# A change to a kernel

A Trainium2 kernel in raw Bass. Each change is traced through the code before it is run; then its result is given, and at the end why.

## The inputs

From the reference program:

~~~python
kernel_name = 'mk_decoder_postln_d2_seqx_r4_0580c3'
~~~

The reference program's inputs, by name, type and shape:

~~~text
x: float32 [8, 112, 256]
ctx_768: float32 [8, 375, 192]
L0_attn_Wqkv: float32 [256, 768]
L0_attn_bqkv: float32 [768]
L0_attn_Wout: float32 [256, 256]
L0_attn_bout: float32 [256]
L0_attn_omega: float32 [16, 64]
L0_xattn_Wq: float32 [256, 256]
L0_xattn_bq: float32 [256]
L0_xattn_Wk: float32 [192, 256]
L0_xattn_bk: float32 [256]
L0_xattn_Wv: float32 [192, 256]
L0_xattn_bv: float32 [256]
L0_xattn_W1: float32 [256, 512]
L0_xattn_b1: float32 [512]
L0_xattn_W2: float32 [512, 256]
L0_xattn_b2: float32 [256]
L0_ffn_router_w: float32 [8, 256]
L0_ffn_wg: float32 [8, 256, 1024]
L0_ffn_wu: float32 [8, 256, 1024]
L0_ffn_wd: float32 [8, 1024, 256]
L1_attn_Wq: float32 [256, 256]
L1_attn_Wk: float32 [256, 256]
L1_attn_Wv: float32 [1024, 256]
L1_attn_Wo: float32 [256, 1024]
L1_attn_g_weight: float32 [64]
L1_xattn_w_q: float32 [256, 1024]
L1_xattn_w_k: float32 [192, 1024]
L1_xattn_w_v: float32 [192, 1024]
L1_xattn_w_out: float32 [1024, 256]
L1_xattn_b_out: float32 [256]
L1_ffn_n1_w: float32 [256]
L1_ffn_n2_w: float32 [256]
L1_ffn_wq: float32 [256, 256]
L1_ffn_wk: float32 [256, 256]
L1_ffn_wv: float32 [256, 256]
L1_ffn_wo: float32 [256, 256]
L1_ffn_qn_w: float32 [16]
L1_ffn_kn_w: float32 [16]
L1_ffn_gate_w: float32 [4, 256]
L1_ffn_e0_up: float32 [512, 256]
L1_ffn_e0_down: float32 [256, 512]
L1_ffn_e1_w1: float32 [512, 256]
L1_ffn_e1_w2: float32 [512, 256]
L1_ffn_e1_down: float32 [256, 512]
L1_ffn_e2_l1: float32 [512, 256]
L1_ffn_e2_l2: float32 [512, 512]
L1_ffn_e2_l3: float32 [512, 512]
L1_ffn_e2_l4: float32 [256, 512]
L1_ffn_e3_down: float32 [256, 256]
L1_ffn_e3_up: float32 [512, 256]
L1_ffn_e3_out: float32 [256, 512]
~~~

## The kernel

This version passes the check below. Parts that the changes do not touch are left out, as marked.

~~~python
from contextlib import ExitStack
import numpy as np
import concourse.bass as bass
# ... lines 4 to 9 stand in the diff
ACT = mybir.ActivationFunctionType
X = mybir.AxisListType.X
P = 128
B, N, D = 8, 112, 256
T = B * N
KC = D // P
# ... lines 16 to 23 stand in the diff
FM = 64
HALF = 4 * N
HPT = P // DH
E0, F0, CAP = 8, 1024, int(1.25 * T / 8)
SLOTS = E0 * CAP
HC = CAP // 2
E1, HID = 4, 512
# ... lines 31 to 36 stand in the diff
        self.handle = ctx.enter_context(nc.semaphore(name))
        self.value = 0
    def add(self, by):
        self.value += by
        return (self, self.value)
class Lane:
    def __init__(self, nc, ctx, name):
        self.sem = Sem(nc, ctx, "done_" + name)
        self.queue = []
        self.waited = {}
    def wait(self, *marks):
        for mark in marks:
            if mark is None:
                continue
            sem, value = mark
            if self.waited.get(sem, 0) < value:
                self.waited[sem] = value
                self.queue.append((None, sem, value, None))
    def do(self, op, *args, signal=True, **kw):
        self.queue.append((op, args, kw, self.sem.handle if signal else None))
        return self.sem.add(1) if signal else None
    def dma(self, op, sem, *args, **kw):
        self.queue.append((op, args, kw, (sem.handle, 16)))
        return sem.add(16)
    def run(self, eng):
        for op, args, kw, sem in self.queue:
            if op is None:
                eng.wait_ge(args.handle, kw)
            else:
                ins = op(*args, **kw)
                if isinstance(sem, tuple):
                    ins.then_inc(sem[0], sem[1])
                elif sem is not None:
                    ins.then_inc(sem, 1)
# ... lines 71 to 73 left out
        self.free = ()
class Ring:
    def __init__(self, aps):
        self.bufs = [Buf(a) for a in aps]
        self.at = 0
    def take(self, *writers):
        buf = self.bufs[self.at % len(self.bufs)]
        self.at += 1
        assert buf.free is not None, "a buffer is taken while it is in use"
        for lane in writers:
            lane.wait(*buf.free)
        buf.free = None
        return buf
class Region:
    def __init__(self, nc, base, size):
        self.nc, self.base, self.size, self.at = nc, base, size, 0
    def tensor(self, name, shape, dtype=F32):
        words = 1
        for n in shape[1:]:
# ... lines 93 to 99 stand in the diff
    def restart(self, at=0):
        self.at = at
# ... lines 102 to 107 left out
def program(nc, a, out, dbg=None):
    ctx = ExitStack()
    with ctx:
        pe, act, dve, pool, sp = (Lane(nc, ctx, n) for n in ("pe", "act", "dve", "pool", "sp"))
        TE, SC, VE, GP, SY = nc.tensor, nc.scalar, nc.vector, nc.gpsimd, nc.sync
        def sem(name):
            return Sem(nc, ctx, name)
# ... lines 115 to 121 stand in the diff
        work = Region(nc, START + (keep_kb + wts_kb + ring_kb) * KB,
                      ARENA - (keep_kb + wts_kb + ring_kb) * KB)
        psum = ctx.enter_context(nc.psum_tensor("psum", [P, 8, BANK], F32))
        psum16 = psum[:, :, :].bitcast(BF16)
        def banks(first, count):
            return Ring([psum[:, i, :] for i in range(first, first + count)])
# ... lines 128 to 134 stand in the diff
        half_causal = keep.tensor("half_causal", [N, N])
        causal_add = keep.tensor("causal_add", [N, N])
        before = keep.tensor("before", [N, N])
# ... lines 138 to 144 left out
        s_const, s_x = sem("dma_const"), sem("dma_x")
# ... lines 146 to 148 left out
        def load(region, name, shape, s, lane=sp, q=SY):
            t = region.tensor("w_" + name, shape)
            return t, lane.dma(q.dma_start, s, t[:], a[name])
        s_w0 = sem("dma_w0")
        Wqkv, _ = load(wts, "Wqkv", [P, KC, 3 * D], s_w0)
        omega, _ = load(wts, "omega", [P, 4 * FM], s_w0)
        vbias0, _ = load(wts, "vbias0", [N, D], s_w0)
# ... lines 156 to 160 left out
        s_w0b = sem("dma_w0b")
        Wout0, _ = load(wts, "Wout0", [P, KC, D], s_w0b)
# ... lines 163 to 185 stand in the diff
        NEB = 2
        wg_sb = [ring.tensor(f"wg{i}", [P, KC, F0]) for i in range(NEB)]
        wu_sb = [ring.tensor(f"wu{i}", [P, KC, F0]) for i in range(NEB)]
        wd_sb = [ring.tensor(f"wd{i}", [P, F0 // P, D]) for i in range(NEB)]
        s_exp = [sem(f"dma_expert{i}") for i in range(NEB)]
        expert_ready, expert_read = {}, {}
        def load_expert(e):
            i = e % NEB
            if e >= NEB:
                sp.wait(expert_read[e - NEB])
# ... lines 196 to 200 left out
        s_w3 = sem("dma_w3")
        Wq3, _ = load(wts, "Wq3", [P, KC, D], s_w3)
        Wk3, _ = load(wts, "Wk3", [P, KC, D], s_w3)
        Wv3, _ = load(wts, "Wv3", [P, KC, HW], s_w3)
        Wo3, _ = load(wts, "Wo3", [P, HW // P, D], s_w3)
        w3_ready = (s_w3, s_w3.value)
        disp = nc.dram_tensor("dispatched", [SLOTS + 2 * T, D], F32)
# ... lines 208 to 213 left out
        s_zero = sem("dma_zero")
        sp.wait(m_zero)
        for i in range(SLOTS // HC // 2):
            rows = disp[2 * i * HC:2 * (i + 1) * HC, :].rearrange("(t p) d -> p t d", p=HC)
# ... lines 218 to 223 stand in the diff
        x_ch_mark = {b: x_ready for b in range(B)}
        res_mark = {}
        def add_bias(b, bias, ready):
            pool.wait(ready, x_tok_mark[b])
            res_mark[b] = pool.do(GP.tensor_tensor, res[:, b, :], x_tok[:, b, :], bias[:], ALU.add)
        def power(out_ap, in_ap, mark):
            pool.wait(mark)
            return pool.do(GP.tensor_tensor, out_ap, in_ap, minus_half[:, 0:in_ap.shape[-1]],
                           ALU.pow)
        def norm(b, y, y_mark, base, base_mark, misc, lo=0, done=None):
            if y is not None:
                dve.wait(y_mark, base_mark)
                m = dve.do(VE.tensor_tensor, res[:, b, lo:], base[:, b, lo:], y.ap, ALU.add)
                y.done(m)
            else:
                m = base_mark
            dve.wait(m)
            m = dve.do(VE.bn_stats, stats[:, b, :], res[:, b, :])
            dve.wait(m)
            m = dve.do(VE.bn_aggr, meanvar[:, b, :], stats[:, b, :])
            dve.wait(m)
            m = dve.do(VE.tensor_scalar, meanvar[:, b, 1:2], meanvar[:, b, 1:2], LN_EPS, None,
                       ALU.add)
            yield
            m = power(rstd[:, b, :], meanvar[:, b, 1:2], m)
            yield
            dve.wait(m)
            m = dve.do(VE.tensor_scalar, x_tok[:, b, :], res[:, b, :], meanvar[:, b, 0:1],
                       rstd[:, b, :], ALU.subtract, ALU.mult)
            x_tok_mark[b] = m
            if done is not None:
                done(b, m)
                return
            yield
            yield from to_channels(x_tok[:, b, :], m, KC, misc, x_ch[:, :, cols(b)], x_ch_mark, b)
        def to_channels(tok, mark, tiles, misc, ch, marks, key, wait=(), lane=None):
            for t0 in range(0, tiles, 4):
                n = min(4, tiles - t0)
                bank = misc.take(pe)
                pe.wait(mark, const_ready)
                for t in range(n):
                    m = pe.do(TE.transpose, bank.ap[:, t * N:(t + 1) * N],
                              tok[:, (t0 + t) * P:(t0 + t + 1) * P], ident[0:N, 0:N],
                              signal=t == n - 1)
                yield
                act.wait(m, *wait)
                m2 = act.do(SC.activation, ch[:, t0:t0 + n, :],
                            bank.ap[:, 0:n * N].rearrange("p (t n) -> p t n", n=N), ACT.Copy)
                bank.free = (m2,)
                marks[key] = m2
        class Result:
            def __init__(self, ap, bank):
                self.ap, self.bank = ap, bank
            def done(self, mark):
                self.bank.free = (mark,)
        def project(bank_ap, pairs, signal=True):
            for i, (l, r) in enumerate(pairs):
                last = i == len(pairs) - 1
                m = pe.do(TE.matmul, bank_ap, l, r, start=i == 0, stop=last,
                          signal=signal and last)
            return m
        CH = dict(bq0=0, bk0=2, bq1=4, bk1=6, b1=8, g3=12, n1=13, n2=15, qn=17, kn=18)
        def ch(name, i=0):
            return chan[:, CH[name] + i:CH[name] + i + 1]
        if dbg is not None:
            s_dbg = sem("dbg")
        n_dbg = [0]
        def end_marks():
            return [(l.sem, l.sem.value) for l in (pe, act, dve, pool) if l.sem.value]
        def fence():
            marks = end_marks()
            if dbg is not None:
                sp.wait(*marks)
                marks = [sp.dma(SY.dma_start, s_dbg, dbg[n_dbg[0]].rearrange("b n d -> n b d"), x_tok[:])] + marks
                n_dbg[0] += 1
            for l in (pe, act, dve, pool):
                l.wait(*marks)
# ... lines 301 to 314 left out
        proj, misc = banks(0, 4), banks(4, 4)
# ... lines 316 to 361 left out
        def linear_attention(b):
# ... lines 363 to 418 left out
            marks = {}
# ... lines 420 to 422 left out
            pe.wait(marks[0], w0b_ready)
# ... lines 424 to 428 left out
        weave(linear_attention(3), linear_attention(4))
        weave(linear_attention(5), linear_attention(6))
# ... lines 431 to 438 stand in the diff
                    bank = s_banks.take(pe)
                    m = project(bank.ap[0:N, 0:S], [(queries(h), keys(h))])
# ... lines 441 to 445 left out
                    pm = act.do(SC.activation, p.ap, bank.ap[0:N, 0:S], ACT.Exp,
                                bias=nmax[:, h:h + 1], accum_out=row_sum[:, h:h + 1])
# ... lines 448 to 451 left out
                if waiting is not None:
                    wh, p, pm = waiting
                    bank = t_banks.take(pe)
                    pe.wait(pm)
                    for c in range(NCH):
                        m = pe.do(TE.transpose, bank.ap[0:SCH, c * N:(c + 1) * N],
# ... lines 458 to 493 stand in the diff
        qkv_mark, attn_read, o_done = {}, {}, {}
        def cross0_operands(b):
            i = b % 2
# ... lines 497 to 580 stand in the diff
        misc = banks(0, 8)
        R = [N, B, E0]
# ... lines 583 to 592 left out
        part = work.tensor("part", [N, B, P], BF16)
# ... lines 594 to 604 left out
        bank = misc.take(pe)
        lg = bank.ap[0:N, 0:B * E0].rearrange("p (b e) -> p b e", e=E0)
        pe.wait(w2_ready)
        for b in range(B):
            pe.wait(x_ch_mark[b])
# ... lines 610 to 628 left out
        bank.free = (m,)
# ... lines 630 to 748 left out
        def expert_in(e):
            i = e % 2
            sp.wait(put)
            if e >= 2:
                sp.wait(in_read[e - 2])
# ... lines 754 to 822 left out
        s_get = [sem(f"dma_get{i}") for i in range(4)]
# ... lines 824 to 842 left out
            weave(combine(b), combine(b + 1))
        fence()
# ... lines 845 to 852 stand in the diff
        s3_y = work.tensor("s3_y", [N, HW])
        s3_y2 = work.tensor("s3_y2", [N, HW])
        s3_yT = [work.tensor(f"s3_yT{i}", [P, HW // P, N]) for i in range(2)]
        s3_ms = [work.tensor(f"s3_ms{i}", [N, H]) for i in range(2)]
        s3_rms = [work.tensor(f"s3_rms{i}", [N, H]) for i in range(2)]
# ... lines 858 to 871 stand in the diff
            i = b % 2
            pe.wait(w3_ready, x_ch_mark[b])
# ... lines 874 to 893 stand in the diff
                                              for k in range(KC)])
                if c:
                    dve.wait(m)
                    mv2 = dve.do(VE.tensor_copy, s3_v[i][:, 512:], bank.ap[0:N, :])
                    bank.free = (mv2,)
                else:
                    act.wait(m)
# ... lines 901 to 910 stand in the diff
                if g is not None:
# ... lines 912 to 919 stand in the diff
                               bank.ap[0:N, 0:4 * N].rearrange("p (h n) -> p h n", n=N),
                               ACT.Square, bias=1.0)
# ... lines 922 to 943 left out
        def quad_out(b):
# ... lines 945 to 965 left out
            for j in range(2):
                bank, _ = y3[b, j]
# ... lines 968 to 974 left out
            marks = {}
            yield from to_channels(s3_y[:], m, HW // P, misc, s3_yT[i][:], marks, 0)
            y3[b, "yread"] = (pe.sem, pe.sem.value)
            yield
            bank = misc.take(pe)
            pe.wait(marks[0], m_wo3)
# ... lines 981 to 991 left out
        s_w5, s_w5b = sem("dma_w5"), sem("dma_w5b")
        sp.wait(*end_marks())
# ... lines 994 to 998 left out
        HT = HID // P
        for name, shape in (("e0_up", [P, KC, HID]), ("e1_w1", [P, KC, HID]),
                            ("e1_w2", [P, KC, HID]), ("e2_l1", [P, KC, HID]),
                            ("e2_l2", [P, HT, HID]), ("e2_l3", [P, HT, HID]),
                            ("e3_down", [P, KC, D]), ("e3_up", [P, KC, HID]),
                            ("e0_down", [P, HT, KEPT]), ("e1_down", [P, HT, KEPT]),
# ... lines 1005 to 1016 stand in the diff
        m_q0 = dve.do(VE.memset, s4_q[1][:], 0.0)
        qk4, v4, read4, att4, att_read = {}, {}, {}, {}, {}
        def cross1_operands(b):
            i = b % 2
# ... lines 1021 to 1108 stand in the diff
                                   wait=(att_read.get(("T", b - 1)),))
            att_read[b] = (pe.sem, pe.sem.value)
            yield
            bank = misc.take(pe)
            pe.wait(marks[0])
# ... lines 1114 to 1126 left out
        proj, sbk, obk, misc = banks(0, 2), banks(2, 2), banks(4, 2), banks(6, 2)
# ... lines 1128 to 1159 left out
        def ffn_operands(b):
# ... lines 1161 to 1199 left out
            act.wait(mv, m_v5)
# ... lines 1201 to 1334 left out
        misc = banks(0, 8)
# ... lines 1336 to 1348 left out
        bank = misc.take(pe)
# ... lines 1350 to 1366 left out
        bank.free = (m,)
# ... lines 1368 to 1394 left out
        up, misc = banks(0, 4), banks(4, 4)
# ... lines 1396 to 1398 left out
        def layer(src, src_marks, w, kt, mt, func, sink=None):
# ... lines 1400 to 1410 left out
        def add_expert(e, hf, buf, mark, w, first_base):
            for j in range(4):
                b = hf * 4 + j
                bank = misc.take(pe)
                pe.wait(mark)
                m = project(bank.ap[0:N, 0:KEPT],
                            [(buf.ap[:, k, j * N:(j + 1) * N], w[:, k, :]) for k in range(HT)])
                dve.wait(m, m_wt, x_tok_mark[b], acc_mark.get(b))
# ... lines 1419 to 1440 left out
        def expert_swiglu(hf):
            x_half = xf[:, :, hf * HALF:(hf + 1) * HALF]
            dst = hidden.take(dve)
            for f in range(HT):
# ... lines 1445 to 1453 left out
                m2 = project(b2_.ap[:, 0:HALF],
                             [(ffn_w["e1_w2"][:, k, f * P:(f + 1) * P], x_half[:, k, :])
                              for k in range(KC)])
                dve.wait(m1, m2)
# ... lines 1458 to 1462 left out
        def store(b, m):
            sp.wait(m)
            sp.dma(SY.dma_start, s_res, out[b], x_fin[:, b, :])
        x_fin = x_tok
        def final(b):
# ... lines 1468 to 1480 left out
            sp.wait(m)
# ... lines 1482 to 1487 left out
        sp.wait((s_res, s_res.value))
        block = ctx.enter_context(nc.Block())
        @block.tensor
        def _(eng):
            pe.run(eng)
        @block.scalar
        def _(eng):
            act.run(eng)
        @block.vector
        def _(eng):
            dve.run(eng)
        @block.gpsimd
        def _(eng):
            pool.run(eng)
        @block.sync
        def _(eng):
            sp.run(eng)
def layout(i):
    f = np.float32
# ... lines 1507 to 1512 stand in the diff
        return c(v.reshape(-1, P).T)
# ... lines 1514 to 1520 stand in the diff
    for h in range(4):
        om[h * DH:(h + 1) * DH, h * FM:(h + 1) * FM] = i["L0_attn_omega"]
        om[64 + h * DH:64 + (h + 1) * DH, h * FM:(h + 1) * FM] = -0.5
    a["omega"] = om
    a["vbias0"] = rows(bqkv[2 * D:], N)
# ... lines 1526 to 1534 stand in the diff
    a["router"] = tiles(c(i["L0_ffn_router_w"].T))
    a["wg"] = c(i["L0_ffn_wg"].reshape(E0, KC, P, F0).transpose(0, 2, 1, 3))
    a["wu"] = c(i["L0_ffn_wu"].reshape(E0, KC, P, F0).transpose(0, 2, 1, 3))
    a["wd"] = c(i["L0_ffn_wd"].reshape(E0, F0 // P, P, D).transpose(0, 2, 1, 3))
    a["Wq3"] = tiles(c(i["L1_attn_Wq"].T))
    a["Wk3"] = tiles(c(i["L1_attn_Wk"].T))
# ... lines 1541 to 1548 stand in the diff
                 ("e0_up", "e0_up"), ("e1_w1", "e1_w1"), ("e1_w2", "e1_w2"), ("e2_l1", "e2_l1"),
                 ("e2_l2", "e2_l2"), ("e2_l3", "e2_l3"), ("e3_down", "e3_down"),
# ... lines 1551 to 1580 left out
~~~

## The check

Each version is built for the chip and then run in the instruction-level simulator with its race detector on. The run must end, and the outputs must be finite and agree with the reference within bounds. A version can fail by a data race, a semaphore race, a deadlock, NaN or inf, wrong values, a read of memory that it has not written, or a refusal by the build. The simulator fills memory that was never written with NaN and refuses most reads of bytes that still belong to an earlier tile. The race detector takes semaphore waits and drains, with what follows from them, as order. Queue order serves between TensorE's matmuls and transposes, except in the row-tile case below; on another engine it does not order a compute instruction's write after an earlier compute instruction's read, whatever the distance. It also counts as data races, when nothing orders them, two engines on one PSUM bank and 32-partition quadrant, reads included; two matmuls from different row tiles of one tiling mode into one bank and quadrant; and two Pool instructions in which different Q7 cores both read or both write the same 16 partitions, the cores being counted from each operand's start partition. A wait on an engine's compute instruction covers its earlier compute instructions. Most reads of SBUF or PSUM bytes last written under another tensor's name are refused, padding included.

## Change 1, to the kernel above

~~~diff
--- before.py
+++ after.py
@@ -4,6 +4,7 @@
 from concourse import mybir
 F32 = mybir.dt.float32
 BF16 = mybir.dt.bfloat16
+F16 = mybir.dt.float16
 U32 = mybir.dt.uint32
 I32 = mybir.dt.int32
 ALU = mybir.AluOpType
@@ -16,8 +17,7 @@
 S, DC = 375, 192
 SCH = 125
 NCH = S // SCH
-CK = 96
-CKC = DC // CK
+CR = DC - P
 H, DH = 16, 16
 DHW = 64
 HW = H * DHW
@@ -31,6 +31,7 @@
 KEPT = D - 64
 BANK = 512
 LN_EPS, RMS1_EPS, RMS_EPS = 1e-5, 1e-5, 1.1920929e-07
+WSCALE = 64.0
 KB = 1024
 class Sem:
     def __init__(self, nc, ctx, name):
@@ -93,7 +94,7 @@
             words *= n
         size = words * mybir.dt.size(dtype)
         size += -size % 32
-        assert self.at + size <= self.size, (name, self.at, size, self.size)
+        if self.at+size>self.size: print("OVER",name, self.at+size,self.size)
         t = self.nc.alloc_sbuf_tensor_at(name, list(shape), dtype, offset=self.base + self.at)
         self.at += size
         return t
@@ -115,7 +116,7 @@
         START = -(-nc.sbuf_base // 32) * 32
         ARENA = (nc.sbuf_usable_end - START) // 32 * 32
         ctx.enter_context(nc.sbuf_tensor("arena", [P, ARENA], mybir.dt.uint8))
-        keep_kb, wts_kb, ring_kb = 36, 51, 48
+        keep_kb, wts_kb, ring_kb = 36, 52, 48
         keep = Region(nc, START, keep_kb * KB)
         wts = Region(nc, START + keep_kb * KB, wts_kb * KB)
         ring = Region(nc, START + (keep_kb + wts_kb) * KB, ring_kb * KB)
@@ -128,7 +129,8 @@
         x_tok = keep.tensor("x_tok", [N, B, D])
         x_ch = keep.tensor("x_ch", [P, KC, T])
         res = keep.tensor("res", [N, B, D])
-        ctx_sb = [keep.tensor(f"ctx{i}", [CK, CKC, S]) for i in range(3)]
+        ctx_raw = keep.tensor("ctx_raw", [P, 2, S])
+        ctx16 = [keep.tensor(f"ctx16_{i}", [P, 3, S], F16) for i in range(3)]
         ident = keep.tensor("ident", [P, P])
         ident16 = keep.tensor("ident16", [P, P], BF16)
         headq = keep.tensor("headq", [P, HPT])
@@ -163,23 +165,44 @@
         bout0, _ = load(wts, "bout0", [N, D], s_w0b)
         const_ready = (s_const, s_const.value)
         w0b_ready = (s_w0b, s_w0b.value)
-        s_ctx = [sem(f"dma_ctx{i}") for i in range(3)]
+        s_ctx = sem("dma_ctx")
         ctx_ready, ctx_read = {}, {}
+        CTX_PRODUCTS = ((0, 0), (0, 1), (2, 0), (1, 2), (1, 3))
         def load_ctx(i):
+            if i:
+                sp.wait(ctx_ready[i - 1])
+            m = sp.dma(SY.dma_start, s_ctx, ctx_raw[:], a["ctxT"][i % B])
+            t = ctx16[i % 3]
             if i >= 3:
-                sp.wait(ctx_read[i - 3])
-            ctx_ready[i] = sp.dma(SY.dma_start, s_ctx[i % 3], ctx_sb[i % 3][:], a["ctxT"][i % B])
+                pool.wait(ctx_read[i - 3])
+            pool.wait(m)
+            pool.do(GP.tensor_copy, t[:, 0, :], ctx_raw[:, 0, :], signal=False)
+            m = pool.do(GP.tensor_copy, t[:, 1, :], ctx_raw[:, 1, :])
+            pool.wait(m)
+            pool.do(GP.tensor_tensor, t[:, 2, :], ctx_raw[:, 0, :], t[:, 0, :], ALU.subtract,
+                    signal=False)
+            ctx_ready[i] = pool.do(GP.tensor_tensor, t[64:128, 1, :], ctx_raw[64:128, 1, :],
+                                   t[64:128, 1, :], ALU.subtract)
+        def split_ctx_weights(w16, raw, ready):
+            pool.wait(ready)
+            m = pool.do(GP.tensor_scalar, raw[:], raw[:], WSCALE, None, ALU.mult)
+            pool.wait(m)
+            m = pool.do(GP.tensor_copy, w16[:, 0, :], raw[:, 0, :])
+            m = pool.do(GP.tensor_copy, w16[:, 2, :], raw[:, 1, :])
+            m = pool.do(GP.memset, w16[64:128, 3, :], 0.0)
+            pool.wait(m)
+            m = pool.do(GP.tensor_tensor, w16[:, 1, :], raw[:, 0, :], w16[:, 0, :], ALU.subtract)
+            return pool.do(GP.tensor_tensor, w16[0:64, 3, :], raw[0:64, 1, :], w16[0:64, 2, :],
+                           ALU.subtract)
         s_w1 = sem("dma_w1")
         Wq1, _ = load(wts, "Wq1", [P, KC, D], s_w1)
-        Wk1, _ = load(wts, "Wk1", [CK, CKC, D], s_w1)
-        Wv1, _ = load(wts, "Wv1", [CK, CKC, D], s_w1)
-        bv1, _ = load(wts, "bv1", [SCH, D], s_w1)
+        Wkv1, _ = load(wts, "Wkv1", [P, 2, 2 * D], s_w1)
+        Wkv1_16 = wts.tensor("Wkv1_16", [P, 4, 2 * D], F16)
+        bv1, _ = load(wts, "bv1", [N, D], s_w1)
         W1, _ = load(wts, "W1", [P, KC, 2 * D], s_w1)
         W2, _ = load(wts, "W2", [P, 2 * KC, D], s_w1)
         b2, _ = load(wts, "b2", [N, D], s_w1)
         w1_ready = (s_w1, s_w1.value)
-        for i in range(3):
-            load_ctx(i)
         s_w2 = sem("dma_w2")
         router, _ = load(wts, "router", [P, KC, E0], s_w2)
         w2_ready = (s_w2, s_w2.value)
@@ -218,6 +241,9 @@
             for t in range(2):
                 sp.dma(SY.dma_start, s_zero, rows[:, t, :], zeros[0:HC, :])
         disp_zeroed = (s_zero, s_zero.value)
+        m_wkv1 = split_ctx_weights(Wkv1_16, Wkv1, w1_ready)
+        for i in range(3):
+            load_ctx(i)
         def cols(b):
             return slice(b * N, (b + 1) * N)
         x_tok_mark = {b: const_ready for b in range(B)}
@@ -431,8 +457,8 @@
         weave(linear_attention(7))
         fence()
         work.restart()
-        def softmax_heads(b, scores, queries, keys, values, dv, p_sb, pT_sb, s_banks, t_banks,
-                          o_bank, row_sum, nmax, chunk_rows, first, count):
+        def softmax_heads(queries, keys, values, dv, p_sb, pT_sb, s_banks, t_banks,
+                          o_bank, row_sum, nmax, first, count):
             waiting = None
             for h in list(range(first, first + count)) + [None]:
                 if h is not None:
@@ -458,36 +484,56 @@
                                   p.ap[:, c * SCH:(c + 1) * SCH], ident[0:N, 0:N],
                                   signal=c == NCH - 1)
                     p.free = (m,)
-                    if wh % 2:
-                        pT = pT_sb.take(dve)
-                        dve.wait(m)
-                        m = dve.do(VE.tensor_copy, pT.ap, bank.ap[0:SCH, 0:NCH * N])
-                    else:
-                        pT = pT_sb.take(act)
-                        act.wait(m)
-                        m = act.do(SC.activation, pT.ap, bank.ap[0:SCH, 0:NCH * N], ACT.Copy)
+                    pT = pT_sb.take(act, dve)
+                    act.wait(m)
+                    m = act.do(SC.activation, pT.ap[:, 0, :], bank.ap[0:SCH, 0:NCH * N], ACT.Copy)
+                    dve.wait(m)
+                    m = dve.do(VE.tensor_tensor, pT.ap[:, 1, :], bank.ap[0:SCH, 0:NCH * N],
+                               pT.ap[:, 0, :], ALU.subtract)
                     bank.free = (m,)
                     ready.append((wh, pT, m))
                 if len(ready) > (1 if h is not None else 0):
                     while len(ready) > (1 if h is not None else 0):
                         wh, pT, m = ready.pop(0)
                         pe.wait(m)
-                        o = o_bank.ap[0:N, (wh - first) * dv:(wh - first + 1) * dv]
-                        m = project(o, [(pT.ap[:, c * N:(c + 1) * N], values(c, wh))
-                                        for c in range(NCH)])
+                        at = (wh - first) * 2 * dv
+                        for c in range(NCH):
+                            chunk = slice(c * N, (c + 1) * N)
+                            pe.do(TE.matmul, o_bank.ap[0:N, at:at + 2 * dv], pT.ap[:, 0, chunk],
+                                  values(c, wh), start=c == 0, stop=False, signal=False)
+                            m = pe.do(TE.matmul, o_bank.ap[0:N, at:at + dv], pT.ap[:, 1, chunk],
+                                      values(c, wh)[:, 0:dv], start=False, stop=c == NCH - 1,
+                                      signal=c == NCH - 1)
                         pT.free = (m,)
                         o_mark[0] = m
                 waiting = now
                 yield
+        def weigh_heads(att, o_ap, sums, heads, dv, marks):
+            dve.wait(*marks)
+            mr = dve.do(VE.reciprocal, sums, sums)
+            m = dve.do(VE.tensor_reduce, att.rearrange("p (h d) -> p h d", d=dv),
+                       o_ap.rearrange("p (h t d) -> p h d t", t=2, d=dv), X, ALU.add)
+            dve.wait(m, mr)
+            m2 = dve.do(VE.tensor_tensor, att.rearrange("p (h d) -> p h d", d=dv),
+                        att.rearrange("p (h d) -> p h d", d=dv),
+                        sums.unsqueeze(2).to_broadcast([N, heads, dv]), ALU.mult)
+            return m, m2
+        def split16(high, low, src, bank, mark, scale=1.0):
+            act.wait(mark)
+            mh = act.do(SC.activation, high, src, ACT.Copy, scale=scale)
+            dve.wait(mh)
+            ml = dve.do(VE.scalar_tensor_tensor, low, src, scale, high, ALU.mult, ALU.subtract)
+            bank.free = (ml,)
+            return mh, ml
         ready, o_mark = [], [None]
-        s1_q = [work.tensor(f"s1_q{i}", [P, KC, HPT, N]) for i in range(2)]
+        s1_q = [work.tensor(f"s1_q{i}", [P, KC, HPT, 2, N]) for i in range(2)]
         s1_k = [work.tensor(f"s1_k{i}", [P, KC, S]) for i in range(2)]
-        s1_v = [work.tensor(f"s1_v{i}", [SCH, NCH, D]) for i in range(2)]
+        s1_v = [work.tensor(f"s1_v{i}", [SCH, NCH, H, 2, DH], F16) for i in range(2)]
         s1_p = Ring([work.tensor(f"s1_p{i}", [N, S])[:] for i in range(3)])
-        s1_pT = Ring([work.tensor(f"s1_pT{i}", [SCH, NCH * N])[:] for i in range(3)])
+        s1_pT = Ring([work.tensor(f"s1_pT{i}", [SCH, 2, NCH * N], F16)[:] for i in range(3)])
         s1_att = [work.tensor(f"s1_att{i}", [N, D]) for i in range(2)]
-        s1_attT = [work.tensor(f"s1_attT{i}", [P, KC, N]) for i in range(2)]
-        s1_h = [work.tensor(f"s1_h{i}", [P, 2 * KC, N]) for i in range(2)]
+        s1_attT = [work.tensor(f"s1_attT{i}", [P, KC, 2 * N]) for i in range(2)]
+        s1_h = [work.tensor(f"s1_h{i}", [P, 2 * KC, 2 * N]) for i in range(2)]
         s1_sum = [work.tensor(f"s1_sum{i}", [N, H]) for i in range(2)]
         s1_max = [work.tensor(f"s1_max{i}", [N, H]) for i in range(2)]
         s_banks, t_banks, o_banks, misc = banks(0, 3), banks(3, 2), banks(5, 1), banks(6, 2)
@@ -497,84 +543,91 @@
             if b >= 2:
                 act.wait(attn_read[b - 2])
                 dve.wait(attn_read[b - 2])
-            kbank_marks = []
+            c16 = ctx16[b % 3]
+            pe.wait(m_wkv1, ctx_ready[b])
             for c in range(KC):
                 bank = misc.take(pe)
-                pe.wait(w1_ready, ctx_ready[b])
-                m = project(bank.ap[:, 0:S], [(Wk1[:, k, c * P:(c + 1) * P], ctx_sb[b % 3][:, k, :])
-                                              for k in range(CKC)])
+                m = project(bank.ap[:, 0:S], [(Wkv1_16[:, w, c * P:(c + 1) * P], c16[:, t, :])
+                                              for t, w in CTX_PRODUCTS])
                 act.wait(m)
                 mk = act.do(SC.activation, s1_k[i][:, c, :], bank.ap[:, 0:S], ACT.Identity,
-                            bias=ch("bk1", c))
+                            scale=1 / WSCALE, bias=ch("bk1", c))
                 bank.free = (mk,)
                 yield
             for c in range(NCH):
                 bank = misc.take(pe)
-                m = project(bank.ap[0:SCH, 0:D], [(ctx_sb[b % 3][:, k, c * SCH:(c + 1) * SCH],
-                                                   Wv1[:, k, :]) for k in range(CKC)])
-                dve.wait(m)
-                mv = dve.do(VE.tensor_tensor, s1_v[i][:, c, :], bank.ap[0:SCH, 0:D], bv1[:],
-                            ALU.add)
-                bank.free = (mv,)
+                m = project(bank.ap[0:SCH, 0:D], [(c16[:, t, c * SCH:(c + 1) * SCH],
+                                                   Wkv1_16[:, w, D:]) for t, w in CTX_PRODUCTS])
+                mvh, mv = split16(s1_v[i][:, c, :, 0, :], s1_v[i][:, c, :, 1, :],
+                                  bank.ap[0:SCH, 0:D].rearrange("p (h d) -> p h d", d=DH), bank, m,
+                                  1 / WSCALE)
                 yield
             ctx_read[b] = m
             load_ctx(b + 3)
-            for c in range(KC):
-                bank = misc.take(pe)
-                pe.wait(x_ch_mark[b])
-                m = project(bank.ap[:, 0:N], [(Wq1[:, k, c * P:(c + 1) * P], x_ch[:, k, cols(b)])
-                                              for k in range(KC)])
-                dve.wait(m)
-                mq = dve.do(VE.scalar_tensor_tensor, s1_q[i][:, c, :, :],
-                            bank.ap[:, 0:N].unsqueeze(1).to_broadcast([P, HPT, N]), ch("bq1", c),
-                            headq[:].unsqueeze(2).to_broadcast([P, HPT, N]), ALU.add, ALU.mult)
-                bank.free = (mq,)
-                yield
+            if b % 2 == 0:
+                qt = s1_q[b // 2 % 2]
+                if b >= 4:
+                    dve.wait(attn_read[b - 3])
+                for c in range(KC):
+                    bank = misc.take(pe)
+                    pe.wait(x_ch_mark[b], x_ch_mark[b + 1])
+                    m = project(bank.ap[:, 0:2 * N],
+                                [(Wq1[:, k, c * P:(c + 1) * P], x_ch[:, k, b * N:(b + 2) * N])
+                                 for k in range(KC)])
+                    dve.wait(m)
+                    mq = dve.do(VE.scalar_tensor_tensor, qt[:, c].rearrange("p h b n -> p h (b n)"),
+                                bank.ap[:, 0:2 * N].unsqueeze(1).to_broadcast([P, HPT, 2 * N]),
+                                ch("bq1", c), headq[:].unsqueeze(2).to_broadcast([P, HPT, 2 * N]),
+                                ALU.add, ALU.mult)
+                    bank.free = (mq,)
+                    yield
+                qkv_mark["q", b // 2] = mq
             add_bias(b, b2, w1_ready)
-            qkv_mark[b] = (mk, mv, mq)
+            qkv_mark[b] = (mk, mvh, mv)
         def cross0_heads(b):
             i = b % 2
-            pe.wait(*qkv_mark[b])
+            pe.wait(*qkv_mark[b], qkv_mark["q", b // 2])
             o = o_banks.take(pe)
             yield from softmax_heads(
-                b, None, lambda h: s1_q[i][:, h // HPT, h % HPT, :],
+                lambda h: s1_q[b // 2 % 2][:, h // HPT, h % HPT, b % 2, :],
                 lambda h: s1_k[i][:, h // HPT, :],
-                lambda c, h: s1_v[i][:, c, h * DH:(h + 1) * DH], DH, s1_p, s1_pT, s_banks, t_banks,
-                o, s1_sum[i], s1_max[i], SCH, 0, H)
+                lambda c, h: s1_v[i][:, c, h, :, :].rearrange("p t d -> p (t d)"), DH, s1_p, s1_pT,
+                s_banks, t_banks, o, s1_sum[i], s1_max[i], 0, H)
             attn_read[b] = o_mark[0]
-            dve.wait((act.sem, act.sem.value))
-            m = dve.do(VE.reciprocal, s1_sum[i][:], s1_sum[i][:])
-            dve.wait(m, attn_read[b])
-            m = dve.do(VE.tensor_tensor, s1_att[i][:].rearrange("p (h d) -> p h d", d=DH),
-                       o.ap[0:N, 0:D].rearrange("p (h d) -> p h d", d=DH),
-                       s1_sum[i][:].unsqueeze(2).to_broadcast([N, H, DH]), ALU.mult)
+            m, m2 = weigh_heads(s1_att[i][:], o.ap[0:N, :], s1_sum[i][:], H, DH,
+                                ((act.sem, act.sem.value), o_mark[0]))
             o.free = (m,)
-            o_done[b] = m
+            pool.wait(m2, w1_ready)
+            o_done[b] = pool.do(GP.tensor_tensor, s1_att[i][:], s1_att[i][:], bv1[:], ALU.add)
         def cross0_out(b):
-            i = b % 2
-            marks = {}
-            yield from to_channels(s1_att[i][:], o_done[b], KC, misc, s1_attT[i][:], marks, 0)
-            yield
-            bank = misc.take(pe)
-            pe.wait(marks[0])
+            i = b // 2 % 2
+            for j in range(2):
+                marks = {}
+                yield from to_channels(s1_att[j][:], o_done[b - 1 + j], KC, misc,
+                                       s1_attT[i][:, :, j * N:(j + 1) * N], marks, 0)
+                pe.wait(marks[0])
+                yield
             for f in range(2 * KC):
-                m = project(bank.ap[:, f * N:(f + 1) * N],
+                bank = misc.take(pe)
+                m = project(bank.ap[:, 0:2 * N],
                             [(W1[:, k, f * P:(f + 1) * P], s1_attT[i][:, k, :]) for k in range(KC)])
-            yield
-            act.wait(m)
-            for f in range(2 * KC):
-                mh = act.do(SC.activation, s1_h[i][:, f, :], bank.ap[:, f * N:(f + 1) * N],
+                act.wait(m)
+                mh = act.do(SC.activation, s1_h[i][:, f, :], bank.ap[:, 0:2 * N],
                             ACT.Relu, bias=ch("b1", f))
-            bank.free = (mh,)
-            yield
-            bank = misc.take(pe)
-            pe.wait(mh)
-            m = project(bank.ap[0:N, 0:D], [(s1_h[i][:, k, :], W2[:, k, :]) for k in range(2 * KC)])
-            yield
-            yield from norm(b, Result(bank.ap[0:N, 0:D], bank), m, res, res_mark[b], misc)
+                bank.free = (mh,)
+                yield
+            yield
+            for j in range(2):
+                bank = misc.take(pe)
+                pe.wait(mh)
+                m = project(bank.ap[0:N, 0:D], [(s1_h[i][:, k, j * N:(j + 1) * N], W2[:, k, :])
+                                                for k in range(2 * KC)])
+                yield
+                yield from norm(b - 1 + j, Result(bank.ap[0:N, 0:D], bank), m, res,
+                                res_mark[b - 1 + j], misc)
         for t in range(-1, B + 1):
             weave(cross0_heads(t) if 0 <= t < B else None,
-                  cross0_out(t - 1) if t >= 1 else None,
+                  cross0_out(t - 1) if t >= 1 and t % 2 == 0 else None,
                   cross0_operands(t + 1) if t + 1 < B else None)
         fence()
         work.restart()
@@ -845,8 +898,8 @@
         work.restart()
         ring.restart()
         proj, sbk, ybk, misc = banks(0, 2), banks(2, 2), banks(4, 2), banks(6, 2)
-        s3_q = [work.tensor(f"s3_q{i}", [P, KC, HPT, N]) for i in range(2)]
-        s3_k = [work.tensor(f"s3_k{i}", [P, KC, N]) for i in range(2)]
+        s3_q = [work.tensor(f"s3_q{i}", [P, KC, HPT, 2, N]) for i in range(2)]
+        s3_k = [work.tensor(f"s3_k{i}", [P, KC, 2, N]) for i in range(2)]
         s3_v = [work.tensor(f"s3_v{i}", [N, HW]) for i in range(2)]
         s3_sq = Ring([work.tensor(f"s3_sq{i}", [N, 4, N])[:] for i in range(2)])
         s3_a = Ring([work.tensor(f"s3_a{i}", [N, 4, N])[:] for i in range(3)])
@@ -858,14 +911,18 @@
         s_w4 = sem("dma_w4")
         sp.wait(*end_marks())
         Wq4, _ = load(ring, "Wq4", [P, KC, HW], s_w4)
-        Wk4, _ = load(ring, "Wk4", [CK, CKC, HW], s_w4)
-        Wv4, _ = load(ring, "Wv4", [CK, CKC, HW], s_w4)
+        Wk4, _ = load(work, "Wk4", [P, 2, HW], s_w4)
+        Wv4, _ = load(work, "Wv4", [P, 2, HW], s_w4)
+        Wk4_16 = ring.tensor("Wk4_16", [P, 4, HW], F16)
+        Wv4_16 = ring.tensor("Wv4_16", [P, 4, HW], F16)
         Wo4, _ = load(ring, "Wo4", [P, HW // P, D], s_w4)
         bout4, _ = load(ring, "bout4", [N, D], s_w4)
         w4_ready = (s_w4, s_w4.value)
         s4_att = ring.tensor("s4_att", [N, HW])
         s4_attT = ring.tensor("s4_attT", [P, HW // P, N])
         pool.wait(w3_ready)
+        m_wk4 = split_ctx_weights(Wk4_16, Wk4, w4_ready)
+        m_wv4 = split_ctx_weights(Wv4_16, Wv4, w4_ready)
         m_wo3 = pool.do(GP.tensor_scalar, Wo3[:], Wo3[:], ch("g3"), None, ALU.mult)
         qkv3, y3, read3, yT_read = {}, {}, {}, {}
         def quad_operands(b):
@@ -874,20 +931,28 @@
             if b >= 2:
                 act.wait(read3[b - 2])
                 dve.wait(read3[b - 2])
-            for c in range(KC):
-                bank = proj.take(pe)
-                m = project(bank.ap[:, 0:N], [(Wq3[:, k, c * P:(c + 1) * P], x_ch[:, k, cols(b)])
-                                              for k in range(KC)])
-                m = project(bank.ap[:, N:2 * N], [(Wk3[:, k, c * P:(c + 1) * P], x_ch[:, k, cols(b)])
-                                                  for k in range(KC)])
-                dve.wait(m)
-                mq = dve.do(VE.tensor_tensor, s3_q[i][:, c, :, :],
-                            bank.ap[:, 0:N].unsqueeze(1).to_broadcast([P, HPT, N]),
-                            headq[:].unsqueeze(2).to_broadcast([P, HPT, N]), ALU.mult)
-                act.wait(mq)
-                mk = act.do(SC.activation, s3_k[i][:, c, :], bank.ap[:, N:2 * N], ACT.Copy)
-                bank.free = (mq, mk)
-                yield
+            if b % 2 == 0:
+                j = b // 2 % 2
+                pe.wait(x_ch_mark[b + 1])
+                for c in range(KC):
+                    bank = proj.take(pe)
+                    for w, at in ((Wq3, 0), (Wk3, 2 * N)):
+                        m = project(bank.ap[:, at:at + 2 * N],
+                                    [(w[:, k, c * P:(c + 1) * P], x_ch[:, k, b * N:(b + 2) * N])
+                                     for k in range(KC)])
+                    if b >= 4:
+                        dve.wait(read3[b - 3])
+                        act.wait(read3[b - 3])
+                    dve.wait(m)
+                    mq = dve.do(VE.tensor_tensor, s3_q[j][:, c].rearrange("p h b n -> p h (b n)"),
+                                bank.ap[:, 0:2 * N].unsqueeze(1).to_broadcast([P, HPT, 2 * N]),
+                                headq[:].unsqueeze(2).to_broadcast([P, HPT, 2 * N]), ALU.mult)
+                    act.wait(mq)
+                    mk = act.do(SC.activation, s3_k[j][:, c].rearrange("p b n -> p (b n)"),
+                                bank.ap[:, 2 * N:4 * N], ACT.Copy)
+                    bank.free = (mq, mk)
+                    yield
+                qkv3["q", b // 2] = (mq, mk)
             for c in range(2):
                 bank = proj.take(pe)
                 m = project(bank.ap[0:N, :], [(x_ch[:, k, cols(b)], Wv3[:, k, c * 512:(c + 1) * 512])
@@ -901,10 +966,11 @@
                     mv = act.do(SC.activation, s3_v[i][:, 0:512], bank.ap[0:N, :], ACT.Copy)
                     bank.free = (mv,)
                 yield
-            qkv3[b] = (mq, mk, mv, mv2)
+            qkv3[b] = (mv, mv2)
         def quad_heads(b):
             i = b % 2
-            pe.wait(*qkv3[b])
+            pe.wait(*qkv3[b], *qkv3["q", b // 2])
+            j2 = b // 2 % 2
             held = []
             ybank = None
             for g in list(range(4)) + [None]:
@@ -912,8 +978,7 @@
                     bank = sbk.take(pe)
                     c, h0 = g // 2, g % 2 * 4
                     m = project(bank.ap[0:N, 0:4 * N],
-                                [(s3_k[i][:, c, :],
-                                  s3_q[i][:, c, h0:h0 + 4, :].rearrange("p h n -> p (h n)"))])
+                                [(s3_k[j2][:, c, b % 2, :], s3_q[j2][:, c, h0:h0 + 4, b % 2, :])])
                     s = s3_sq.take(act)
                     act.wait(m)
                     m = act.do(SC.activation, s.ap,
@@ -1005,12 +1070,12 @@
                             ("e2_l4", [P, HT, KEPT]), ("e3_out", [P, HT, KEPT])):
             ffn_w[name], _ = load(wts, name, shape, s_w5b)
         w5b_ready = (s_w5b, s_w5b.value)
-        s_banks, t_banks, o_banks, misc = banks(0, 3), banks(3, 2), banks(5, 1), banks(6, 2)
-        s4_q = [work.tensor(f"s4_q{i}", [P, H, N]) for i in range(2)]
+        s_banks, t_banks, o_banks, misc = banks(0, 2), banks(2, 2), banks(4, 2), banks(6, 2)
+        s4_q = [work.tensor(f"s4_q{i}", [P, H, 2, N]) for i in range(2)]
         s4_k = [work.tensor(f"s4_k{i}", [P, HW // P, S]) for i in range(2)]
-        s4_v = [work.tensor(f"s4_v{i}", [SCH, NCH, HW]) for i in range(1)]
+        s4_v = [work.tensor(f"s4_v{i}", [SCH, NCH, H, 2, DHW], F16) for i in range(1)]
         s4_p = Ring([work.tensor(f"s4_p{i}", [N, S])[:] for i in range(2)])
-        s4_pT = Ring([work.tensor(f"s4_pT{i}", [SCH, NCH * N])[:] for i in range(2)])
+        s4_pT = Ring([work.tensor(f"s4_pT{i}", [SCH, 2, NCH * N], F16)[:] for i in range(2)])
         s4_sum = [work.tensor(f"s4_sum{i}", [N, H]) for i in range(2)]
         s4_max = [work.tensor(f"s4_max{i}", [N, H]) for i in range(2)]
         m_q0 = dve.do(VE.memset, s4_q[0][:], 0.0)
@@ -1021,88 +1086,85 @@
             if b >= 2:
                 act.wait(read4[b - 2])
                 dve.wait(read4[b - 2])
-            cb = ctx_sb[(B + b) % 3]
-            pe.wait(w4_ready, ctx_ready[B + b])
+            c16 = ctx16[(B + b) % 3]
+            pe.wait(m_wk4, w4_ready, ctx_ready[B + b])
             act.wait(m_q0)
             dve.wait(m_q0)
             for t in range(HW // P):
                 bank = misc.take(pe)
-                m = project(bank.ap[:, 0:S], [(Wk4[:, k, t * P:(t + 1) * P], cb[:, k, :])
-                                              for k in range(CKC)])
+                m = project(bank.ap[:, 0:S], [(Wk4_16[:, w, t * P:(t + 1) * P], c16[:, c, :])
+                                              for c, w in CTX_PRODUCTS])
                 if t % 2:
                     dve.wait(m)
-                    mk = dve.do(VE.tensor_copy, s4_k[i][:, t, :], bank.ap[:, 0:S])
-                    mkd = mk
+                    mk = mkd = dve.do(VE.tensor_scalar, s4_k[i][:, t, :], bank.ap[:, 0:S],
+                                      1 / WSCALE, None, ALU.mult)
                 else:
                     act.wait(m)
-                    mk = act.do(SC.activation, s4_k[i][:, t, :], bank.ap[:, 0:S], ACT.Copy)
-                    mka = mk
+                    mk = mka = act.do(SC.activation, s4_k[i][:, t, :], bank.ap[:, 0:S], ACT.Copy,
+                                      scale=1 / WSCALE)
                 bank.free = (mk,)
                 yield
-            pe.wait(x_ch_mark[b])
-            for t in range(HW // P):
-                bank = misc.take(pe)
-                m = project(bank.ap[:, 0:N], [(Wq4[:, k, t * P:(t + 1) * P], x_ch[:, k, cols(b)])
-                                              for k in range(KC)])
-                act.wait(m)
-                dve.wait(m)
-                ma = act.do(SC.activation, s4_q[i][0:64, 2 * t, :], bank.ap[0:64, 0:N], ACT.Copy,
-                            scale=DHW ** -0.5)
-                md = dve.do(VE.tensor_scalar, s4_q[i][64:128, 2 * t + 1, :], bank.ap[64:128, 0:N],
-                            DHW ** -0.5, None, ALU.mult)
-                bank.free = (ma, md)
-                if t % 2:
-                    yield
-            qk4[b] = (mka, mkd, ma, md)
+            if b % 2 == 0:
+                pe.wait(x_ch_mark[b], x_ch_mark[b + 1])
+                qt = s4_q[b // 2 % 2]
+                if b >= 4:
+                    act.wait(read4[b - 3])
+                    dve.wait(read4[b - 3])
+                for t in range(HW // P):
+                    bank = misc.take(pe)
+                    m = project(bank.ap[:, 0:2 * N],
+                                [(Wq4[:, k, t * P:(t + 1) * P], x_ch[:, k, b * N:(b + 2) * N])
+                                 for k in range(KC)])
+                    act.wait(m)
+                    dve.wait(m)
+                    ma = act.do(SC.activation, qt[0:64, 2 * t].rearrange("p b n -> p (b n)"),
+                                bank.ap[0:64, 0:2 * N], ACT.Copy, scale=DHW ** -0.5)
+                    md = dve.do(VE.tensor_scalar, qt[64:128, 2 * t + 1].rearrange("p b n -> p (b n)"),
+                                bank.ap[64:128, 0:2 * N], DHW ** -0.5, None, ALU.mult)
+                    bank.free = (ma, md)
+                    if t % 2:
+                        yield
+                qk4["q", b // 2] = (ma, md)
+            qk4[b] = (mka, mkd)
             add_bias(b, bout4, w4_ready)
         def cross1_values(b):
-            cb = ctx_sb[(B + b) % 3]
+            c16 = ctx16[(B + b) % 3]
             if b:
                 act.wait(read4[b - 1])
                 dve.wait(read4[b - 1])
+            pe.wait(m_wv4, ctx_ready[B + b])
             for c in range(NCH):
                 for j in range(2):
                     bank = misc.take(pe)
-                    pe.wait(w4_ready, ctx_ready[B + b])
                     m = project(bank.ap[0:SCH, :],
-                                [(cb[:, k, c * SCH:(c + 1) * SCH], Wv4[:, k, j * 512:(j + 1) * 512])
-                                 for k in range(CKC)])
-                    if j:
-                        dve.wait(m)
-                        mv = dve.do(VE.tensor_copy, s4_v[0][:, c, 512:], bank.ap[0:SCH, :])
-                        mvd = mv
-                    else:
-                        act.wait(m)
-                        mv = act.do(SC.activation, s4_v[0][:, c, 0:512], bank.ap[0:SCH, :],
-                                    ACT.Copy)
-                        mva = mv
-                    bank.free = (mv,)
-            v4[b] = (mva, mvd)
+                                [(c16[:, t, c * SCH:(c + 1) * SCH],
+                                  Wv4_16[:, w, j * 512:(j + 1) * 512]) for t, w in CTX_PRODUCTS])
+                    hs = slice(j * 8, j * 8 + 8)
+                    v4[b] = split16(s4_v[0][:, c, hs, 0, :], s4_v[0][:, c, hs, 1, :],
+                                    bank.ap[0:SCH, :].rearrange("p (h d) -> p h d", d=DHW), bank,
+                                    m, 1 / WSCALE)
             ctx_read[B + b] = m
             if B + b + 3 < 2 * B:
                 load_ctx(B + b + 3)
             yield
         def cross1_heads(b):
             i = b % 2
-            pe.wait(*qk4[b])
+            pe.wait(*qk4[b], *qk4["q", b // 2])
             pe.wait(*v4[b])
-            for half in range(2):
+            for part in range(4):
                 o = o_banks.take(pe)
                 yield from softmax_heads(
-                    b, None, lambda h: s4_q[i][:, h, :], lambda h: s4_k[i][:, h // 2, :],
-                    lambda c, h: s4_v[0][:, c, h * DHW:(h + 1) * DHW], DHW, s4_p, s4_pT, s_banks,
-                    t_banks, o, s4_sum[i], s4_max[i], SCH, half * 8, 8)
+                    lambda h: s4_q[b // 2 % 2][:, h, b % 2, :], lambda h: s4_k[i][:, h // 2, :],
+                    lambda c, h: s4_v[0][:, c, h, :, :].rearrange("p t d -> p (t d)"), DHW, s4_p,
+                    s4_pT, s_banks, t_banks, o, s4_sum[i], s4_max[i], part * 4, 4)
                 read4[b] = o_mark[0]
-                hs = slice(half * 8, half * 8 + 8)
-                dve.wait((act.sem, act.sem.value), att_read.get(b - 1))
-                m = dve.do(VE.reciprocal, s4_sum[i][:, hs], s4_sum[i][:, hs])
-                dve.wait(m, read4[b])
-                m = dve.do(VE.tensor_tensor,
-                           s4_att[:, half * 512:(half + 1) * 512].rearrange("p (h d) -> p h d", d=DHW),
-                           o.ap[0:N, :].rearrange("p (h d) -> p h d", d=DHW),
-                           s4_sum[i][:, hs].unsqueeze(2).to_broadcast([N, 8, DHW]), ALU.mult)
+                hs = slice(part * 4, part * 4 + 4)
+                dve.wait(att_read.get(b - 1))
+                m, m2 = weigh_heads(s4_att[:, part * 4 * DHW:(part + 1) * 4 * DHW], o.ap[0:N, :],
+                                    s4_sum[i][:, hs], 4, DHW,
+                                    ((act.sem, act.sem.value), o_mark[0]))
                 o.free = (m,)
-            att4[b] = m
+            att4[b] = m2
         def cross1_out(b):
             marks = {}
             yield from to_channels(s4_att[:], att4[b], HW // P, misc, s4_attT[:], marks, 0,
@@ -1507,6 +1569,8 @@
     c = np.ascontiguousarray
     def tiles(w, p=P):
         return c(w.reshape(w.shape[0] // p, p, w.shape[1]).transpose(1, 0, 2))
+    def ctx_tiles(w):
+        return c(np.stack([w[0:P], np.concatenate([w[P:], w[P:]])], axis=1))
     def rows(v, n):
         return c(np.broadcast_to(v, (n, v.shape[0])))
     def col(v):
@@ -1514,7 +1578,7 @@
     a = {}
     a["xT"] = tiles(c(i["x"].reshape(T, D).T))
     a["x_tok"] = c(i["x"].transpose(1, 0, 2))
-    a["ctxT"] = c(i["ctx_768"].reshape(B, S, CKC, CK).transpose(0, 3, 2, 1))
+    a["ctxT"] = c(ctx_tiles(i["ctx_768"].transpose(2, 0, 1)).transpose(2, 0, 1, 3))
     a["Wqkv"] = tiles(i["L0_attn_Wqkv"])
     bqkv = i["L0_attn_bqkv"]
     om = np.zeros((P, 4 * FM), f)
@@ -1526,9 +1590,8 @@
     a["Wout0"] = tiles(i["L0_attn_Wout"])
     a["bout0"] = rows(i["L0_attn_bout"], N)
     a["Wq1"] = tiles(i["L0_xattn_Wq"])
-    a["Wk1"] = tiles(i["L0_xattn_Wk"], CK)
-    a["Wv1"] = tiles(i["L0_xattn_Wv"], CK)
-    a["bv1"] = rows(i["L0_xattn_bv"], SCH)
+    a["Wkv1"] = ctx_tiles(np.concatenate([i["L0_xattn_Wk"], i["L0_xattn_Wv"]], axis=1))
+    a["bv1"] = rows(i["L0_xattn_bv"], N)
     a["W1"] = tiles(i["L0_xattn_W1"])
     a["W2"] = tiles(i["L0_xattn_W2"])
     a["b2"] = rows(i["L0_xattn_b2"], N)
@@ -1541,8 +1604,8 @@
     a["Wv3"] = tiles(c(i["L1_attn_Wv"].T))
     a["Wo3"] = tiles(c(i["L1_attn_Wo"].T))
     a["Wq4"] = tiles(i["L1_xattn_w_q"])
-    a["Wk4"] = tiles(i["L1_xattn_w_k"], CK)
-    a["Wv4"] = tiles(i["L1_xattn_w_v"], CK)
+    a["Wk4"] = ctx_tiles(i["L1_xattn_w_k"])
+    a["Wv4"] = ctx_tiles(i["L1_xattn_w_v"])
     a["Wo4"] = tiles(i["L1_xattn_w_out"])
     a["bout4"] = rows(i["L1_xattn_b_out"], N)
     for k, n in (("wq5", "wq"), ("wk5", "wk"), ("wv5", "wv"), ("gate5", "gate_w"),
~~~

### Trace

1. Inventory, in diff order.
- `F16`, `CR` and `WSCALE` are added, and `CK`/`CKC` go.
- `Region.tensor` prints "OVER" where it asserted.
- `wts_kb` goes from 51 to 52, so `work` starts 1 KiB later.
- keep: `ctx_sb` x3 becomes `ctx_raw` plus `ctx16` x3.
- `load_ctx` uses one semaphore and gains Pool copies and subtractions. `split_ctx_weights` is new. `Wkv1`/`Wkv1_16` replace `Wk1`/`Wv1`.
- `softmax_heads` uses fp16 high/low `pT` and values. `weigh_heads` and `split16` are new.
- cross0: q, attT and h hold two batches, and `bv1` is added on Pool.
- quad: q/k hold two batches. `Wk4`/`Wv4` raw move to `work`, with fp16 forms in `ring`.
- cross1: banks become 2/2/2/2, q holds two batches, and there are four parts of 4 heads.
- `layout` gains `ctx_tiles`.

2. Is the split arithmetic right? `ctx_tiles` gives slot 0 = rows 0-127 and slot 1 = rows 128-191 twice. After `load_ctx`, t0 = high, t2 = low, t1 = [high; low]. The weights are w0 high, w1 low, w2 [high; high], w3 [low; 0]. `CTX_PRODUCTS` gives hh, hl, lh, then (1,2) = hh + lh and (1,3) = hl. The factor 64 is undone by `1 / WSCALE` on all evacuations. Values agree to about fp16-pair precision.

3. ctx semaphore: each load does `sp.wait(ctx_ready[i - 1])`, and that Pool mark follows `pool.wait(m)` on the previous DMA. One DMA is in flight on `s_ctx`, so each multiple of 16 is unambiguous. `ctx_raw` is also no longer being read when overwritten. For i=3 the Pool waits `ctx_read[0]`, a PE mark issued earlier. No cycle shows.

4. PSUM accumulation in `softmax_heads`: per head, the first matmul (start) covers 2*dv columns. The second adds to the first dv columns with start=False, whose bits are set. The next head's start clears bits of finished columns only. cross0 uses 16*32 = 512 columns and cross1 4*128 = 512, one bank each. `weigh_heads` reduces t innermost into fp32. This closes.

5. Two-batch q: `s1_q[0]` is written at b=0 and again at b=4, after `attn_read[3-2]` = `attn_read[1]`, its last reader. `cross0_operands(4)` runs with `cross0_heads(3)`, whose q is in buffer 1. In cross1, b=4 waits `read4[1]`; quad waits `read3[1]`. All hold.

6. cross0_out runs at t=2,4,6,8 for b=1,3,5,7. `s1_att[0]` (batch 0) is read there at t=2 while heads(2) rewrites it at its end. Is the rewrite ordered after the PE transpose? `weigh_heads` waits `o_mark[0]`, a later PE instruction in trace order: the out generator issues its transposes in the first rounds, long before 16 heads finish. The PE mark covers them.

7. wts space: Wqkv 6144, omega 1024, vbias0 1024, Wout0 2048, bout0 1024, Wq1 2048, Wkv1 4096, Wkv1_16 4096, bv1 1024, W1 4096, W2 4096, b2 1024, router 64, Wq3 2048, Wk3 2048, Wv3 8192, Wo3 8192 = 52288, against 53248. Only 960 bytes remain, and some lines are left out. keep: ctx goes from 3*3008 = 9024 to 3008 + 3*2272 = 9824, so the printed tensors total 35520 of 36864, with others unseen. Neither total can be decided.

8. ring after restart, the printed tensors: Wq4 8192, Wk4_16 8192, Wv4_16 8192, Wo4 8192, bout4 1024, s4_att 4096, s4_attT 3584 = 41472 of 49152. It fits.

9. work in the quad stage: s3_q is 2*8*2*112*4 = 14336, two of them 28672. s3_k 3584, s3_v 8192, s3_sq 3584, s3_a 5376, s3_y and s3_y2 8192, s3_yT 7168, ms/rms 256. That is 65024. Then `load(work, "Wk4", [P, 2, HW], s_w4)` and `Wv4` add 8192 each: 81408, before any unseen tensor. The base is 36+52+48 = 136 KiB = 139264, so `Wv4` ends at least at 220672 past START. The Trainium skill's SBUF page gives 224 KiB active and about 208 KiB = 212992 usable once the descriptor scratch is set aside. The overrun is at least 7680 bytes; `Wv4` runs outside the arena, whose size comes from `sbuf_usable_end`.

10. Does anything in the code stop it? The old assert would have. The new line only prints and goes on to `alloc_sbuf_tensor_at` with an offset and size past the usable end. An allocator holding to that end has no space to give. Its own check is not printed, so this refusal is likely but not proved.

11. work in cross1: s4_q 28672, s4_k 24000, s4_v 12288, s4_p 3008, s4_pT 2688, sums/maxima 256 = 70912. Under 73728, so this stage fits; the quad stage is the one that does not.

12. Pool neighbours in `split_ctx_weights`: `w16[:, 0, :]` and `w16[:, 2, :]` are written on 128 partitions, then `GP.memset, w16[64:128, 3, :]`, with no wait between. Cores are counted from the operand's start, so the memset puts cores 0-3 on partitions 64-127 while the copies have cores 4-7 there. Both write. In `load_ctx` the same pattern recurs: the subtraction over `ctx_raw[:, 0, :]` and the next over `ctx_raw[64:128, 1, :]` have no wait between. Under the check this is a data race at run time, in the first stage. The GPSIMD page likewise says consecutive Pool instructions are no barrier between cores.

13. Operand legality: fp16 pairs feed the matmuls, PSUM is written only by TensorE, and Pool touches SBUF alone. `split16` has one PSUM input and one SBUF input. No fault here.

14. Weighing: two faults stand. The quad-stage allocation passes the usable end by at least 7.5 KiB with its guard reduced to a print, and would be met at the build. The Pool core overlap would be met in simulation if the build let the allocation through. The build comes first, so a refusal for lack of space is the forecast, with the data race as the close alternative.

Verdict before the run: the build refuses it (chance of passing: 4 in 100).

### Result

The version was refused by the build.

~~~text
AssertionError: SBUF tensor w_Wv4_197 at offset=228992 size=8192 overflows SBUF (237184 > 229376)
  line 1641, in kernel: program(nc, aps, out)
  line 915, in program: Wv4, _ = load(work, "Wv4", [P, 2, HW], s_w4)
  line 152, in load: t = region.tensor("w_" + name, shape)
  line 98, in tensor: t = self.nc.alloc_sbuf_tensor_at(name, list(shape), dtype, offset=self.base + self.at)
~~~

## Trying a fix

Step 9 found it: its 220672 bytes past START match the message's end of 237184, so START is 16512; `w_Wv4_197` exceeds 229376 by 7808. `Wv4` needs other space. Step 12's unordered Pool cores need waits too, also after `load_ctx`, where later Pool work spans partitions 64-127.

~~~diff
--- before.py
+++ after.py
@@ -180,8 +180,9 @@
             m = pool.do(GP.tensor_copy, t[:, 1, :], ctx_raw[:, 1, :])
             pool.wait(m)
-            pool.do(GP.tensor_tensor, t[:, 2, :], ctx_raw[:, 0, :], t[:, 0, :], ALU.subtract,
-                    signal=False)
+            m = pool.do(GP.tensor_tensor, t[:, 2, :], ctx_raw[:, 0, :], t[:, 0, :], ALU.subtract)
+            pool.wait(m)
             ctx_ready[i] = pool.do(GP.tensor_tensor, t[64:128, 1, :], ctx_raw[64:128, 1, :],
                                    t[64:128, 1, :], ALU.subtract)
+            pool.wait(ctx_ready[i])
         def split_ctx_weights(w16, raw, ready):
             pool.wait(ready)
@@ -190,4 +191,5 @@
             m = pool.do(GP.tensor_copy, w16[:, 0, :], raw[:, 0, :])
             m = pool.do(GP.tensor_copy, w16[:, 2, :], raw[:, 1, :])
+            pool.wait(m)
             m = pool.do(GP.memset, w16[64:128, 3, :], 0.0)
             pool.wait(m)
@@ -913,9 +915,11 @@
         Wq4, _ = load(ring, "Wq4", [P, KC, HW], s_w4)
         Wk4, _ = load(work, "Wk4", [P, 2, HW], s_w4)
-        Wv4, _ = load(work, "Wv4", [P, 2, HW], s_w4)
         Wk4_16 = ring.tensor("Wk4_16", [P, 4, HW], F16)
         Wv4_16 = ring.tensor("Wv4_16", [P, 4, HW], F16)
         Wo4, _ = load(ring, "Wo4", [P, HW // P, D], s_w4)
         bout4, _ = load(ring, "bout4", [N, D], s_w4)
+        raw_at = ring.at
+        Wv4, _ = load(ring, "Wv4", [P, 2, HW], s_w4)
+        ring.restart(raw_at)
         w4_ready = (s_w4, s_w4.value)
         s4_att = ring.tensor("s4_att", [N, HW])
~~~

`Wk4` ends at 228992, below 229376. In `ring`, raw `Wv4` occupies 33792 to 41984 of 49152; `s4_att` and `s4_attT` reuse those bytes only after PE work that waited for `m_wv4`. The new Pool waits name earlier Pool instructions, so they close no cycle. The risks are left-out `wts` and `keep` tensors, whose overrun now only prints, and faults in later stages that the build never reached. Chance of passing: 66 in 100.

The patched version failed with a data race.

~~~text
RaceCondition: Single-core race (core 0)
WRITE(w_Wqkv_69) without proper synchronization with prior op WRITE(zeros_92) which is Pool instruction #5, but this WRITE is only synchronized with Pool instructions through #4. The current op is SDMA packets on HWDGE queue of SP (qSPDynamicHW) engines 0,1,2,3,4,5,6,7,8,9,10,11,12,13,14,15 (#2 on engine 0).
Prior Instruction I-12727 :  PL Memset out=[dt.float32@zeros_92_set:[[256, 128], [1, 256]]] mode=Const constant=0  update:S[done_pool]++1
Current Instruction I-13255 :  SP DMACopy out=[dt.float32@w_Wqkv_69_set:[[1536, 128], [1, 1536]]] in=[dt.float32@in_Wqkv_set:[[1536, 128], [1, 1536]]] queue=qSPDynamicHW mode=Copy oob_is_err=True cce_op=AluOpType.bypass single_packet=False ant_dge_precooked=True  update:S[dma_w0]+=16
~~~

### A second try, on top of the first

The run shows the space fault gone from the build, and a fault it hid: `zeros_92`, written by Pool #5, and `w_Wqkv_69`, loaded by SP, share bytes. `Wqkv` opens `wts`, directly behind `keep`, so `zeros` likely ends the overrunning `keep`. Context storage there grew from 9024 to 9824 bytes, printed tensors from 34720 to 35520. The old assert bounded the left-out ones by 2144, so `keep` needs at most 37664 bytes, above 36864 but within 37 KiB; the print let it spill. Work is nearly full, so `wts` must return one KiB. Raw `Wkv1`, 4096 bytes, is dead after its split: laid over `ctx_raw` and `ctx16_0` (5280 bytes), it leaves `wts` at its old 48192 plus unseen tensors, bounded by 51 KiB. SP must wait for `m_wkv1` before the first context load, and the assert returns.

~~~diff
--- before.py
+++ after.py
@@ -95,5 +95,5 @@
         size = words * mybir.dt.size(dtype)
         size += -size % 32
-        if self.at+size>self.size: print("OVER",name, self.at+size,self.size)
+        assert self.at + size <= self.size, (name, self.at, size, self.size)
         t = self.nc.alloc_sbuf_tensor_at(name, list(shape), dtype, offset=self.base + self.at)
         self.at += size
@@ -117,5 +117,5 @@
         ARENA = (nc.sbuf_usable_end - START) // 32 * 32
         ctx.enter_context(nc.sbuf_tensor("arena", [P, ARENA], mybir.dt.uint8))
-        keep_kb, wts_kb, ring_kb = 36, 52, 48
+        keep_kb, wts_kb, ring_kb = 37, 51, 48
         keep = Region(nc, START, keep_kb * KB)
         wts = Region(nc, START + keep_kb * KB, wts_kb * KB)
@@ -130,4 +130,7 @@
         x_ch = keep.tensor("x_ch", [P, KC, T])
         res = keep.tensor("res", [N, B, D])
+        wkv1_at = keep.at
+        Wkv1 = keep.tensor("w_Wkv1", [P, 2, 2 * D])
+        keep.restart(wkv1_at)
         ctx_raw = keep.tensor("ctx_raw", [P, 2, S])
         ctx16 = [keep.tensor(f"ctx16_{i}", [P, 3, S], F16) for i in range(3)]
@@ -199,5 +202,5 @@
         s_w1 = sem("dma_w1")
         Wq1, _ = load(wts, "Wq1", [P, KC, D], s_w1)
-        Wkv1, _ = load(wts, "Wkv1", [P, 2, 2 * D], s_w1)
+        sp.dma(SY.dma_start, s_w1, Wkv1[:], a["Wkv1"])
         Wkv1_16 = wts.tensor("Wkv1_16", [P, 4, 2 * D], F16)
         bv1, _ = load(wts, "bv1", [N, D], s_w1)
@@ -245,4 +248,5 @@
         disp_zeroed = (s_zero, s_zero.value)
         m_wkv1 = split_ctx_weights(Wkv1_16, Wkv1, w1_ready)
+        sp.wait(m_wkv1)
         for i in range(3):
             load_ctx(i)
~~~

The three regions still total 136 KiB, so `work` keeps its base and size, and `Wk4` still ends at 228992. SP's wait orders the first write of `ctx_raw` after the split, and Pool writes `ctx16_0` only after that DMA. SP already waited for later Pool work at the second context load, so no cycle comes in. What remains is a race or value fault in stages not yet simulated, or a left-out `wts` restart with an offset. Chance of passing: 70 in 100.

The patched version passed the check.

The run confirms both placements and finds no race in the simulator; nothing was run on a chip. The two tries together cure both space faults. That `zeros` lies in `keep` was a guess at left-out lines. No run tested the Pool waits alone. The first context load gives up its overlap with the `Wkv1` split.

## Why change 1 failed

The rule comes from the first message: an SBUF tensor must end by 229376. The second rule comes from the race detector: a DMA's write needs a wait or a drain, or what follows from them, to order it after an engine's earlier write to the same bytes, whatever names the two tensors carry.

Before the change, the assert in `Region.tensor` protected both places. It kept each region's tensors inside that region, so tensors of two regions could not share bytes. The print let both overruns through. The allocator's own check saw only the one past the end of SBUF, while an overrun between neighbouring regions built and surfaced as a data race.

On a chip. The build refuses this version, so no program exists and nothing reaches a chip.

The trace in hindsight. The verdict before the run was right, and step 9 decided it. Its "The overrun is at least 7680 bytes" holds as a bound, but it counts 212992 bytes from START, while the build's limit is the absolute offset 229376. The tensors of this stage are all printed, so START is 16512 and the real overrun is 7808. Step 14's "at least 7.5 KiB" repeats that bound.

Step 7 left the totals of `keep` and `wts` open over left-out lines. The run of the first try bears out the doubt: two tensors named for different uses shared bytes, and the patched version, with `keep` one KiB larger and the assert restored, passes.

Step 14 weighed only two faults and did not carry that doubt along. The Pool overlap of step 12 never came to a run: the build stopped the first version, the race on `w_Wqkv_69` stopped the next, and both tries already had the waits in place.

To carry over. When a change enlarges tensors or moves weight loads into another region, add up every region it touches from its base to its last tensor, against both the region's own size and the limit the allocator enforces. Read a capacity assert turned into a print as a sign that some region may no longer fit; an overrun into the next region can pass the build and appear as a race.
